# A change to a kernel

A Trainium2 kernel in raw Bass. Each change is traced through the code before it is run; then its result is given, and at the end why.

## The inputs

From the reference program:

~~~python
kernel_name = 'mk_adj_ffn_d1_adj_r2_80bec1'
~~~

The reference program's inputs, by name, type and shape:

~~~text
x: float32 [2048, 512]
adj: float32 [2048, 2048]
L0_gnn_adj_scaling_factor: float32 []
L0_gnn_weight: float32 [512, 512]
L0_gnn_wgt_alpha: float32 []
L0_gnn_act_alpha: float32 []
L0_gnn_act_alpha2: float32 []
L0_ffn_Wr: float32 [512, 16]
L0_ffn_br: float32 [16]
L0_ffn_W1: float32 [16, 512, 512]
L0_ffn_b1: float32 [16, 512]
L0_ffn_g1: float32 [16, 512]
L0_ffn_be1: float32 [16, 512]
L0_ffn_W2: float32 [16, 512, 512]
L0_ffn_b2: float32 [16, 512]
~~~

## The kernel

This version passes the check below. Parts that the changes do not touch are left out, as marked.

~~~python
from contextlib import ExitStack
import numpy as np
import concourse.bass as bass
from concourse import mybir
ALU = mybir.AluOpType
ACT = mybir.ActivationFunctionType
F32 = mybir.dt.float32
F32R = mybir.dt.float32r
I32 = mybir.dt.int32
AX_X = mybir.AxisListType.X
P = 128
N = 2048
D = 512
E = 16
T = N // P
C = D // P
TOP = 2
SLOTS = (TOP * N - E) // P + E
SLOTS += SLOTS % 2
TAB = SLOTS + 6
TQ = 4
STEPS = T // 2
WINDOWS = 2 * (T - TQ)
ROW = D + E
PAGES = 16
BATCHES = ((0, 4), (4, 4), (8, 3), (11, 3), (14, 2))
def transposed_after(t):
    return (2, 3, 5, 6, 9)[t] if t < 5 else 4 * (t - TQ) + 6
def routed_after(t):
    return transposed_after(t) + 1
def added_in(t):
    return (1, 1, 2, 3, 3)[t] if t < 5 else 2 * (t - TQ) + 3
def normed_in(t):
    return t + 1 if t < 5 else 2 * (t - TQ) + 3
def copied_in(t):
# ... lines 36 to 55 stand in the diff
    COLS[_name] = (_at, _at + _w)
    _at += _w
CONSTS = _at
def constants():
    k = np.zeros((P, CONSTS), np.float32)
    p = np.arange(P)
    def put(name, v):
        a, b = COLS[name]
        k[:, a:b] = v
    put("ident", np.eye(P))
    put("tri", p[:, None] < p[None, :])
    put("ones", 1.0)
    put("minus_row", -p[None, :])
    put("iota_page", P * np.arange(E * PAGES)[None, :])
# ... lines 70 to 84 stand in the diff
    put("neg_half", -0.5)
    put("minus_one", -1.0)
    return k
class Chain:
    def __init__(self, eng, sem):
        self.eng, self.sem = eng, sem
        self.base, self.n, self.i, self.per = 0, 0, None, 0
    def link(self, ins):
        self.need(self.mark(ins))
# ... lines 94 to 104 left out
def gnn_moe_program(nc, x, adj_steps, gnn_w, scalars, wr, br, w1, b1, g1, be1, w2, b2, consts, xn_rows, bias_dram, out):
    with ExitStack() as ctx:
        usable = nc.sbuf_usable_end
        first = (nc.sbuf_base + 31) // 32 * 32
        where = [first]
        def place(name, shape, dt):
            size = int(np.prod(shape[1:])) * 4
            t = nc.alloc_sbuf_tensor_at(name, shape, dt, offset=where[0])
            where[0] += (size + 31) // 32 * 32
            assert where[0] <= usable, (name, where[0], usable)
            return t
        def sem(name):
            return ctx.enter_context(nc.semaphore(name))
# ... lines 118 to 125 left out
        two_rows = place("two_rows", [P, P], F32R)
        w_raw = place("w_raw", [P, 2, 2, C * D], F32)
# ... lines 128 to 130 left out
        mv = place("mv", [P, T, 2], F32)
        rstd = place("rstd", [P, T, 2], F32)
        tok_i = place("tok_i", [P, TAB], I32)
        scat_i = place("scat_i", [P, TAB], I32)
# ... lines 135 to 155 stand in the diff
        plan = place("plan", [P, SLOTS // 2], I32)
        begins = place("begins", [P, SLOTS // 2], I32)
        pairs = place("pairs", [P, 1], I32)
        end_fixed = where[0]
        sup = place("sup", [P, T, D], F32R)
# ... lines 161 to 166 stand in the diff
        end_adj = where[0]
        w_int = place("w_int", [P, C * D], F32R)
        x_sb = place("x_sb", [P, T, D], F32)
        hits_at = where[0]
        gw_raw = place("gw_raw", [P, C * D], F32)
        relu_sb = place("relu_sb", [P, 2, D], F32)
        end_hits = where[0]
        xn = place("xn", [P, 2, D], F32)
# ... lines 175 to 178 left out
        where[0] = end_fixed
        w_hi = place("w_hi", [P, 2, 2 * C * D], F32R)
        w_lo = place("w_lo", [P, 2, 2 * C * D], F32R)
        end_w = where[0]
        where[0] = max(end_w, end_adj)
# ... lines 184 to 192 left out
        idx_s = place("idx_s", [P, 1], I32)
        h_stats = place("h_stats", [P, 2, 6], F32)
        h_mv = place("h_mv", [P, 2, 2], F32)
# ... lines 196 to 204 stand in the diff
            return k_sb[:, a:b]
        consts_in = sem("consts_in")
        scalars_in = sem("scalars_in")
# ... lines 208 to 234 left out
        acc_read = sem("acc_read")
        mid_ok = sem("mid_ok")
        mid_rstd = sem("mid_rstd")
        xn_ok = sem("xn_ok")
        xn_tp = sem("xn_tp")
        xn_t_ok = sem("xn_t_ok")
        router_mm = sem("router_mm")
        logits_ok = sem("logits_ok")
        mid_out = [sem(f"mid_out{i}") for i in range(2)]
# ... lines 244 to 249 left out
        dense_ok = sem("dense_ok")
        gates_out = sem("gates_out")
        picked = sem("picked")
        ranks = sem("ranks")
# ... lines 254 to 266 stand in the diff
        raw_in = [sem(f"raw{n}_in") for n in (1, 2)]
        split_hi = [sem(f"split{n}_hi") for n in (1, 2)]
        split_lo = [sem(f"split{n}_lo") for n in (1, 2)]
        gathered = [sem(f"gathered{i}") for i in range(2)]
        x_tp = sem("x_tp")
# ... lines 272 to 288 left out
        def acc_bank(t):
            return ps[:, t if t < TQ else 4 + t % 2, :]
        def side_bank(i):
            return ps[:, 4 + i, :]
        def norm_bank(t):
# ... lines 294 to 303 stand in the diff
            return ps[:, 2 + par, :]
        def ht_ps(par):
            return ps[:, 4 + par, :]
        def y_ps(par):
            return ps[:, 6 + par, :]
# ... lines 309 to 318 left out
        def _(sp):
            sp.dma_start(sc[:, :], scalars).then_inc(scalars_in, 16)
            sp.dma_start(gw_raw[:, :], gnn_w).then_inc(gw_in, 16)
            sp.dma_start(k_sb[:, :], consts).then_inc(consts_in, 16)
# ... lines 323 to 325 left out
            def load_adj(n):
                return sp.dma_start(adj_raw[:, n % 2, :], adj_steps[n * P:(n + 1) * P, :]).then_inc(adj_in[n % 2], 16)
            def give_gates(b):
                t0, n = BATCHES[b]
                sp.wait_ge(dense_ok, b + 1)
                sp.dma_start(xn_rows[t0 * P:(t0 + n) * P, D:ROW].rearrange("(t p) e -> p t e", p=P),
                             dense[:, t0:t0 + n, :]).then_inc(gates_out, 16)
            for n in range(STEPS + WINDOWS):
# ... lines 334 to 342 stand in the diff
            HALF = C * D // 2
            def load_layer(n, e, at, par, ring):
                sp.dma_start(bias_row[n][0:2, ring].bitcast(F32), bias_dram[n, e]).then_inc(raw_in[n], 16)
                for h in range(2):
                    sp.dma_start(w_raw[:, n, par, h * HALF:(h + 1) * HALF],
                                 w_dram[n][at, h * HALF:(h + 1) * HALF]).then_inc(raw_in[n], 16)
            def load_static(n, e):
                if e >= 1:
                    sp.wait_ge(raw_in[n], e * 48)
                if e >= 2:
                    sp.wait_ge(split_lo[n], e - 1)
                load_layer(n, e, slice(e * P, (e + 1) * P), e % 2, slice(e % 4 * D, (e % 4 + 1) * D))
            sp.wait_ge(bias_ok, 1)
            for n in range(2):
                for h, half in enumerate((bias_hi, bias_lo)):
                    sp.dma_start(bias_dram[n, :, h, :], half[32 * n:32 * n + E, :].bitcast(F32)).then_inc(bias_out, 16)
            sp.wait_ge(bias_out, 64)
            sp.wait_ge(bias_zero, 2)
            for n, e in ((0, 0), (1, 0), (0, 1), (1, 1)):
# ... lines 362 to 367 stand in the diff
                    sp.wait_ge(raw_in[n], j * 96 + 48 * ahead)
                    sp.sem_inc(sp_turn, 1)
                    sp.wait_ge(split_lo[n], j * 2 + (ahead - 1))
                    sp.sem_inc(sp_turn, 1)
                    load_layer(n, bass.ds(j * 2 + ahead, 1), bass.ds(j * 2 * P + ahead * P, P), ahead % 2,
# ... lines 373 to 376 left out
        def _(pool):
            own = Chain(pool, pool_own)
# ... lines 379 to 382 left out
            neg_half = const("neg_half")
# ... lines 384 to 386 left out
            for row in bias_row:
                pool.memset(row[:, :].bitcast(F32), 0.0).then_inc(bias_zero, 1)
            neg_half = const("neg_half")
            pool.wait_ge(consts_in, 16)
# ... lines 391 to 396 stand in the diff
            pool.tensor_tensor(rstd[:, :, 0], rstd[:, :, 1], neg_half.to_broadcast([P, T]), ALU.pow).then_inc(x_rstd, 1)
            def tile_rstd(t):
# ... lines 399 to 450 stand in the diff
                    bass.IndirectOffsetOnAxis(ap=tok_i[:, s:s + 1], axis=0)).then_inc(gathered[s % 2], 16)
            for i in range(2):
                pool.wait_ge(mid_out[i], 16 * T)
            pool.wait_ge(gates_out, 16 * len(BATCHES))
# ... lines 455 to 462 stand in the diff
            live = pool.value_load(pairs[0:1, 0:1], min_val=1, max_val=SLOTS // 2)
            def fetch(s):
                pool.wait_ge(gate_ok, s + 4)
                gather(s + 5)
            def slot_rstd(s):
                par = s % 2
                pool.wait_ge(h_var, s + 1)
                pool.tensor_tensor(h_rs[:, par, 0:1], h_rs[:, par, 2:3], neg_half, ALU.pow).then_inc(h_rstd, 1)
# ... lines 471 to 506 left out
        def _(act):
            def hi_step(par, arrived, before):
                act.wait_ge(adj_in[par], arrived)
                if before is not None:
                    act.wait_ge(adj_mm, before + 1)
                act.activation(adj_hi[:, par, :], adj_raw[:, par, :], ACT.Copy, scale=small[:, 0:1]).then_inc(adj_hi_ok, 1)
            def g_hi(t, par):
                act.wait_ge(xq_t, t + 1)
                act.activation(xq_hi[:, par, :], side_bank(par), ACT.Copy, bias=-MAGIC).then_inc(xq_hi_ok, 1)
            def g_relu(t, par):
                act.wait_ge(sup_mm, t + 1)
# ... lines 518 to 530 stand in the diff
            def finish_t(t):
                act.wait_ge(xn_tp, t + 1)
                act.activation(xn_t[:, t % 2, :], norm_bank(t), ACT.Copy).then_inc(xn_t_ok, 1)
            def g_sup(t, par):
                act.wait_ge(sup_round, t + 1)
                act.activation(sup[:, :, :].rearrange("p t d -> p (t d)")[:, bass.ds(t * D, D)], relu_sb[:, par, :],
                               ACT.Copy, bias=-MAGIC).then_inc(sup_ok, 1)
# ... lines 538 to 559 left out
            def gate_exp(b):
                t0, n = BATCHES[b]
                act.wait_ge(gate_d, b + 1)
                act.activation(gates[:, 1, t0:t0 + n], gates[:, 0, t0:t0 + n], ACT.Exp).then_inc(exp_ok, 1)
            for w in range(WINDOWS):
                n = STEPS + w
                hi_step(n % 2, 16 * (n // 2 + 1), n - 1)
                if w == 4:
# ... lines 568 to 579 stand in the diff
                act.activation(w_hi[:, n, par * C * D:(par + 1) * C * D], w_raw[:, n, par, :], ACT.Copy).then_inc(split_hi[n], 1)
            finish_t(T - 2)
            gate_exp(3)
# ... lines 583 to 606 stand in the diff
                act.activation(xt_hi[:, par, :], xt_ps(par), ACT.Copy).then_inc(x_hi_ok, 1)
            def gated(n, par, landed):
                act.wait_ge(mm2, n + 1)
                act.wait_ge(scattered[par], landed)
                act.activation(y_sb[:, par, :], y_ps(par), ACT.Copy, scale=gate[:, bass.ds(n + 1, 1)]).then_inc(y_ok, 1)
            def split_next(n, e, start):
                with act.If(start == 1):
                    at = bass.ds(((e + 1) & 1) * (C * D), C * D)
                    act.wait_ge(raw_in[n], e * 48 + 96)
                    act.activation(w_hi[:, n, at], w_raw[:, n, :, :].rearrange("p a n -> p (a n)")[:, at],
                                   ACT.Copy).then_inc(split_hi[n], 1)
            def slot_gate(s, par, e):
                act.activation(gate[:, s + 1:s + 2] if isinstance(s, int) else gate[:, bass.ds(s + 1, 1)],
                               xg[:, par, bass.ds(e + D, 1)], ACT.Copy).then_inc(gate_ok, 1)
            for i in range(2):
# ... lines 622 to 628 stand in the diff
            slot_gate(1, 1, expert_in(word, 1))
            slot_x_hi(2, 0)
            slot_gate(2, 0, expert_in(word, 2))
            split_next(0, expert_in(word, 1), starts_in(word, 1))
            def slot(s, par, word, landed):
                e_s, e_a = expert_in(word, par), expert_in(word, par + 2)
                act.wait_ge(h_tp, s + 1)
                for c in range(C):
                    ins = act.activation(g_sb[:, par, c * P:(c + 1) * P], ht_ps(par)[:, c * P:(c + 1) * P],
                                         ACT.Gelu, scale=g1_sb[:, bass.ds(e_s * C + c, 1)],
                                         bias=be1_sb[:, bass.ds(e_s * C + c, 1)])
# ... lines 640 to 658 left out
        def _(dve):
            own = Chain(dve, dve_own)
# ... lines 661 to 766 left out
            def split(n, par, ready):
                dve.wait_ge(split_hi[n], ready)
                dve.tensor_tensor(w_lo[:, n, par * C * D:(par + 1) * C * D], w_raw[:, n, par, :],
                                  w_hi[:, n, par * C * D:(par + 1) * C * D].bitcast(F32), ALU.subtract).then_inc(split_lo[n], 1)
# ... lines 771 to 773 left out
            def statistics(t):
                dve.wait_ge(acc_read, t + 1)
                link(dve.bn_stats(stats[:, t % 4, :], x_sb[:, t, :]))
                dve.bn_aggr(mv[:, t, :], stats[:, t % 4, :]).then_inc(mid_ok, 1)
            def add_br(t):
                dve.wait_ge(router_mm, t + 1)
                dve.tensor_tensor(logits[:, t, :], router_ps(t), br_sb[:, :],
                                  ALU.add).then_inc(logits_ok, 1)
            def split_bias():
                dve.wait_ge(bias_in, 32)
                link(dve.tensor_copy(bias_hi[:, :], b_raw[:, :]))
                dve.tensor_tensor(bias_lo[:, :], b_raw[:, :], bias_hi[:, :].bitcast(F32), ALU.subtract).then_inc(bias_ok, 1)
                dve.tensor_copy(two_rows[:, :], const("two_rows").to_broadcast([P, P])).then_inc(rows_ok, 1)
            def add_tile(t):
# ... lines 788 to 798 stand in the diff
                    ins = dve.max(top[:, t, :], logits[:, t, :])
                link(ins)
                dve.tensor_tensor(gates[:, 0, tiles], top[:, tiles, 1], top[:, tiles, 0], ALU.subtract).then_inc(gate_d, 1)
                link(dve.tensor_tensor(cd, own_l, top[:, tiles, 0:TOP].rearrange("p t k -> p k t").unsqueeze(3)
                                       .to_broadcast([P, TOP, n, E]), ALU.is_equal))
                link(dve.scalar_tensor_tensor(flat, flat, -64.0, const("iota_e")[:, 0:TOP * n * E], ALU.mult, ALU.add))
# ... lines 805 to 817 stand in the diff
            def gate_values(b):
                t0, n = BATCHES[b]
                tiles = slice(t0, t0 + n)
                dve.wait_ge(exp_ok, b + 1)
                link(dve.tensor_scalar(gates[:, 2, tiles], gates[:, 1, tiles], 1.0, None, ALU.add))
                link(dve.reciprocal(gates[:, 2, tiles], gates[:, 2, tiles]))
# ... lines 824 to 854 stand in the diff
                    add_tile(first)
                lo_step(w % 2, STEPS + w + 1)
                if w == 4:
                    split_bias()
                if not w % 2 and first is not None:
# ... lines 860 to 863 left out
                    if biased_in(t) == w:
                        add_br(t)
# ... lines 866 to 893 stand in the diff
            for h in range(2):
                ins = dve.tensor_scalar(sel[:, h, :], const("iota_slot_1"), pl[:, 8 + h:9 + h], None, ALU.is_equal)
            ins.then_inc(sel_ok, 1)
            dve.wait_ge(compact_mm, 1)
            dve.tensor_scalar(tok_i[:, :], compact_ps, -1.0, 0.0, ALU.add, ALU.max).then_inc(tok_ok, 1)
# ... lines 899 to 906 stand in the diff
            def slot_stats(s, par):
                dve.wait_ge(mm1, s + 1)
# ... lines 909 to 911 left out
                dve.tensor_scalar(h_rs[:, par, 2:3], h_mv[:, par, 1:2], LN_EPS, None, ALU.add).then_inc(h_var, 1)
            def split_next(n, e, start):
                with dve.If(start == 1):
                    dve.wait_ge(split_hi[n], e + 2)
                    for h in range(2):
                        at = bass.ds(((e + 1) & 1) * (C * D) + h * (C * D // 2), C * D // 2)
# ... lines 918 to 924 left out
            def slot(s, par, word):
                dve.wait_ge(g_hi_ok, s + 1)
                dve.tensor_tensor(gt_lo[:, par, :], g_sb[:, par, :], gt_hi[:, par, :].bitcast(F32),
                                  ALU.subtract).then_inc(g_lo_ok, 1)
# ... lines 929 to 931 left out
                slot_stats(s + 2, par)
                split_next(0, expert_in(word, par + 2), starts_in(word, par + 2))
# ... lines 934 to 940 stand in the diff
            split(1, 0, 1)
            slot_h_hat(0, 0)
# ... lines 943 to 955 left out
        def _(pe):
            ident = const("ident")
            ones = const("ones")
# ... lines 959 to 1027 left out
            def finish_t(t):
                pe.wait_ge(xn_ok, t + 1)
                if t >= 2:
                    pe.wait_ge(xn_t_ok, t - 1)
# ... lines 1032 to 1034 left out
                ins.then_inc(xn_tp, 1)
            def router(t):
                pe.wait_ge(xn_t_ok, t + 1)
                if t >= 2:
                    pe.wait_ge(logits_ok, t - 1)
                for c in range(C):
                    ins = pe.matmul(router_ps(t), xn_t[:, t % 2, c * P:(c + 1) * P],
# ... lines 1042 to 1102 stand in the diff
                for c in range(C):
                    ins = pe.transpose(xt_ps(par)[:, c * P:(c + 1) * P], xg[:, par, c * P:(c + 1) * P], ident)
                ins.then_inc(x_tp, 1)
            def layer(dst, n, par, e, act_hi, act_lo, done):
                pe.matmul(dst, two_rows[:, :], bias_row[n][:, bass.ds((e & 3) * D, D)], start=True, stop=False)
                for c in range(C):
                    at = bass.ds((e & 1) * (C * D) + c * D, D)
# ... lines 1110 to 1130 left out
                layer_1(s + 2, par, e_ahead)
            pe.wait_ge(rows_ok, 1)
            pe.wait_ge(tok_ok, 1)
# ... lines 1134 to 1140 stand in the diff
            layer_1(1, 1, expert_in(word, 1))
            slot(0, 0, None, expert_in(word, 2), 32)
            slot(1, 1, expert_in(word, 0), expert_in(word, 3), 48)
            with pe.Fori(1, SLOTS // 2) as j:
                with pe.If(j < live):
                    before = expert_in(load_plan(pe, j - 1), 1)
# ... lines 1147 to 1152 left out
def kernel(x, adj, L0_gnn_adj_scaling_factor, L0_gnn_weight, L0_gnn_wgt_alpha, L0_gnn_act_alpha, L0_gnn_act_alpha2,
# ... lines 1154 to 1165 left out
    def rows(v):
# ... lines 1167 to 1170 left out
    ins = {
        "x": np.asarray(x),
        "adj_steps": adj_by_step(np.asarray(adj)),
        "gnn_w": chunked(L0_gnn_weight),
        "scalars": rows(scalars),
        "wr": chunked(L0_ffn_Wr),
# ... lines 1177 to 1194 left out
~~~

## The check

Each version is built for the chip and then run in the instruction-level simulator with its race detector on. The run must end, and the outputs must be finite and agree with the reference within bounds. A version can fail by a data race, a semaphore race, a deadlock, NaN or inf, wrong values, a read of memory that it has not written, or a refusal by the build. The simulator fills memory that was never written with NaN and refuses most reads of bytes that still belong to an earlier tile.

## Change 1, to the kernel above

~~~diff
--- before.py
+++ after.py
@@ -36,20 +36,24 @@
     return (2, 3, 4, 4, 6)[t] if t < 5 else 2 * (t - TQ) + 4
 def biased_in(t):
     return (routed_after(t) + 3) // 2
-PICK_IN = (6, 12, 18, 24)
-PLACE_IN = (8, 14, 20)
-RANKS_AFTER = (12, 24, 36)
-TABLE_AFTER = (20, 32, 44)
-EARLY_HITS = 3
-ROUTED_BEFORE = (6, 9, 12, 14, 16)
+PICK_IN = (6, 12, 18)
+CHOOSE_IN = (8, 14, 20)
+FIND_IN = (10, 16, 22)
+RANKS_AFTER = (16, 28, 40)
+TABLE_AFTER = (30, 42)
+HITS_IN = {10: (0, 2), 11: (0, 3), 12: (0, 4), 13: (0, 5), 14: (0, 7), 15: (0, 8),
+           16: (1, 2), 17: (1, 3), 18: (1, 4), 19: (1, 5), 20: (1, 7), 21: (1, 8), 22: (2, 2), 23: (2, 3)}
+ROWS_BEHIND = {8: (0, 0, 4), 9: (0, 4, 8), 11: (1, 0, 4), 12: (1, 4, 8), 14: (2, 0, 6)}
+DENSE_BEHIND = {8: 0, 11: 1, 14: 2}
+NO_WORD = sum((E - 1) * E ** i for i in range(5))
 LN_EPS = 1e-5
 MAGIC = 1.5 * 2.0 ** 23
 PAGE_MAGIC = P * MAGIC
 N_ACT = 15.0
 N_WGT = 7.0
 _WIDTHS = [("ident", P), ("tri", P), ("ones", P), ("minus_row", P), ("iota_page", E * PAGES), ("iota_slot_1", TAB),
-           ("iota_e", TOP * TQ * E), ("token_1", T), ("two_rows", 1), ("dump_row_1", 1), ("count_up", E), ("plan_mask", 5 * E),
-           ("page", 1), ("page_1", 1), ("expert_15", 2), ("page_0", 1), ("first_rank", E),
+           ("iota_e", TOP * TQ * E), ("token_1", T), ("two_rows", 1), ("dump_row_1", 1), ("plan_mask", 5 * E),
+           ("page", 1), ("page_1", 1), ("word_of", 2 * 5), ("begin_of", 2), ("first_rank", E),
            ("neg_half", 1), ("minus_one", 1)]
 COLS, _at = {}, 0
 for _name, _w in _WIDTHS:
@@ -70,15 +74,15 @@
     put("iota_slot_1", np.arange(TAB)[None, :] + 1)
     put("iota_e", np.tile(np.arange(E), TOP * TQ)[None, :])
     put("token_1", P * np.arange(T)[None, :] + p[:, None] + 1)
-    put("count_up", P - 1 - P * PAGES * np.arange(E)[None, :])
     mine = np.stack([p // PAGES, p // PAGES + E // 2], 1)
     before = np.arange(E)[None, None, :] < mine[:, :, None]
     own = np.arange(E)[None, None, :] == mine[:, :, None]
-    put("plan_mask", np.concatenate([before, own, np.ones((P, 1, E))], 1).reshape(P, 5 * E))
+    put("plan_mask", np.concatenate([before, own, np.ones((P, 1, E))], 1).reshape(P, 5 * E) / P)
     put("page", (p % PAGES)[:, None])
     put("page_1", (p % PAGES + 1)[:, None])
-    put("expert_15", mine - (E - 1))
-    put("page_0", (p % PAGES == 0)[:, None])
+    starts = (p % PAGES == 0)[:, None] * (mine < E - 1)
+    put("word_of", np.concatenate([(mine - (E - 1)) * E ** i + starts * (i < 4) * 2 ** (20 + i) for i in range(5)], 1))
+    put("begin_of", (p % PAGES == 0)[:, None] * np.array([1, 2]))
     put("first_rank", (p == 0)[:, None] * P * PAGES * np.arange(E)[None, :])
     put("two_rows", (p < 2)[:, None])
     put("dump_row_1", (N + p + 1)[:, None])
@@ -135,21 +139,24 @@
         gate = place("gate", [P, TAB + 1], F32)
         top = place("top", [P, T, 8], F32)
         mask = place("mask", [P, TOP, T, E], F32)
-        chosen = place("chosen", [P, T, E], F32)
-        so_far = place("so_far", [P, T + 1, E], F32)
+        chosen = place("chosen", [P, T, E], F32R)
+        so_far = place("so_far", [P, T + 1, E], F32R)
         cand = place("cand", [P, TOP * TQ * E], F32)
         low = place("low", [P, TOP, TQ], F32)
         placed = place("placed", [P, 2, TOP, TQ], F32)
-        where_f = place("where_f", [P, 2, TOP, TQ], F32)
+        where_f = place("where_f", [P, 2, 2, TOP, TQ], F32)
         gates = place("gates", [P, 4, T], F32)
         dense = place("dense", [P, T, E], F32)
-        scratch = place("scratch", [P, len(BATCHES), E], F32)
+        scratch = place("scratch", [P, T, E], F32)
+        tri_r = place("tri_r", [P, P], F32R)
+        ones_r = place("ones_r", [P, P], F32R)
+        ident_r = place("ident_r", [P, P], F32R)
+        first_r = place("first_r", [P, E], F32R)
+        tab_rows = place("tab_rows", [P, E * PAGES], F32R)
         tab_sb = place("tab_sb", [P, 2, P], F32)
         sel = place("sel", [P, 2, TAB], F32)
-        slots_f = place("slots_f", [P, 8, TAB], F32)
         dumps = place("dumps", [P, TAB], F32)
-        pages_i = place("pages_i", [P, 2, E], I32)
-        pages_f = place("pages_f", [P, E], F32)
+        pages_f = place("pages_f", [P, 2, E], F32)
         picks = place("picks", [P, 5, E], F32)
         pl = place("pl", [P, 16], F32)
         used_i = place("used_i", [P, 1], I32)
@@ -161,6 +168,7 @@
         adj_raw = place("adj_raw", [P, 2, 2 * D], F32)
         adj_hi = place("adj_hi", [P, 2, 2 * D], F32R)
         adj_lo = place("adj_lo", [P, 2, 2 * D], F32R)
+        xq_at = where[0]
         xq = place("xq", [P, 2, D], F32)
         xq_hi = place("xq_hi", [P, 2, D], F32R)
         xq_lo = place("xq_lo", [P, 2, D], F32R)
@@ -196,9 +204,11 @@
         h_rs = place("h_rs", [P, 2, 4], F32)
         assert where[0] <= hits_at
         where[0] = hits_at
-        hit_val = place("hit_val", [P, 2 * TQ, E * PAGES], F32R)
-        hit_row = place("hit_row", [P, 2 * TQ, P], F32R)
+        hit_sets = [(place("hit_val0", [P, 2 * TQ, E * PAGES], F32R), place("hit_row0", [P, 2 * TQ, P], F32R))]
         assert where[0] <= end_hits
+        where[0] = xq_at
+        hit_sets.append((place("hit_val1", [P, 2 * TQ, E * PAGES], F32R), place("hit_row1", [P, 2 * TQ, P], F32R)))
+        assert where[0] <= end_adj
         ps = ctx.enter_context(nc.psum_tensor("ps", [P, 8, D], F32))
         def const(name):
             a, b = COLS[name]
@@ -254,13 +264,14 @@
         placed_ok = sem("placed_ok")
         hits_ok = sem("hits_ok")
         rows_hit = sem("rows_hit")
+        rows_off = sem("rows_off")
+        rounded = sem("rounded")
+        tab_rows_ok = sem("tab_rows_ok")
         table_mm = sem("table_mm")
         tab_ok = sem("tab_ok")
         sel_ok = sem("sel_ok")
-        pages_ok = sem("pages_ok")
         compact_mm = sem("compact_mm")
         words_mm = sem("words_mm")
-        words_in = sem("words_in")
         tok_ok = sem("tok_ok")
         table_ok = sem("table_ok")
         gate_ok = sem("gate_ok")
@@ -294,10 +305,11 @@
             return ps[:, 6 + t % 2, :]
         def router_ps(t):
             return ps[:, t % 2, 0:E]
-        rank_ps = ps[:, 1, :]
-        table_ps = ps[:, 2:4, 0:P]
-        compact_ps = ps[:, 4, 0:TAB]
-        words_ps = ps[:, 5, 0:2 * TAB]
+        rank_ps = ps[:, 3, :]
+        table_ps = ps[:, 2, 0:E * PAGES]
+        table_t_ps = ps[:, 4:7:2, 0:P]
+        compact_ps = ps[:, 5, 0:TAB]
+        words_ps = ps[:, 7, 0:SLOTS]
         def xt_ps(par):
             return ps[:, par, :]
         def h_ps(par):
@@ -334,9 +346,9 @@
                 if n >= 2:
                     sp.wait_ge(adj_lo_ok, n - 1)
                 load_adj(n)
-                if n == STEPS + 12:
+                if n == STEPS + 14:
                     give_gates(0)
-                if n == STEPS + 18:
+                if n == STEPS + 20:
                     give_gates(1)
             give_gates(2)
             w_dram = (w1, w2)
@@ -362,6 +374,7 @@
                 load_static(n, e)
             give_gates(3)
             give_gates(4)
+            sp.wait_ge(x_tp, 2)
             load_static(0, 2)
             with sp.Fori(1, E // 2 - 1) as j:
                 for n, ahead in ((1, 0), (0, 1), (1, 1), (0, 2)):
@@ -391,6 +404,9 @@
             for h in range(2):
                 pool.dma_start(out[N + h * P // 2:N + (h + 1) * P // 2, :], k_sb[h * P // 2:(h + 1) * P // 2, 0:D]
                                ).then_inc(scattered[h], 16)
+            for dst, name in ((tri_r, "tri"), (ones_r, "ones"), (ident_r, "ident"), (first_r, "first_rank")):
+                ins = pool.tensor_copy(dst[:, :], const(name))
+            ins.then_inc(rounded, 1)
             pool.wait_ge(w_var, 1)
             pool.tensor_tensor(small[:, 13:14], small[:, 12:13], neg_half, ALU.pow).then_inc(w_rstd, 1)
             pool.wait_ge(x_var, 1)
@@ -399,52 +415,39 @@
                 pool.wait_ge(mid_ok, t + 1)
                 own.link(pool.tensor_scalar(rstd[:, t, 1:2], mv[:, t, 1:2], LN_EPS, None, ALU.add))
                 own.link(pool.tensor_tensor(rstd[:, t, 0:1], rstd[:, t, 1:2], neg_half, ALU.pow))
-                pool.tensor_scalar(rstd[:, t, 1:2], mv[:, t, 0:1], rstd[:, t, 0:1], -1.0, ALU.mult, ALU.mult
-                                   ).then_inc(mid_rstd, 1)
+                ins = pool.tensor_scalar(rstd[:, t, 1:2], mv[:, t, 0:1], rstd[:, t, 0:1], -1.0, ALU.mult, ALU.mult)
+                ins.then_inc(mid_rstd, 1)
+            def last_rstd(t):
+                pool.wait_ge(mid_ok, t + 1)
+                own.link(pool.tensor_scalar(rstd[:, t, 1:2], mv[:, t, 1:2], LN_EPS, None, ALU.add))
+                pool.tensor_tensor(rstd[:, t, 0:1], rstd[:, t, 1:2], neg_half, ALU.pow).then_inc(mid_rstd, 1)
             def dense_gates(b):
                 t0, n = BATCHES[b]
+                tiles = slice(t0, t0 + n)
+                first, second = (gates[:, 2 + k, tiles].unsqueeze(2).to_broadcast([P, n, E]) for k in range(2))
                 pool.wait_ge(gate_parts, b + 1)
-                for t in range(t0, t0 + n):
-                    own.link(pool.tensor_scalar(scratch[:, b, :], mask[:, 1, t, :], gates[:, 3, t:t + 1], None, ALU.mult))
-                    own.link(pool.tensor_scalar(dense[:, t, :], mask[:, 0, t, :], gates[:, 2, t:t + 1], None, ALU.mult))
-                    ins = pool.tensor_tensor(dense[:, t, :], dense[:, t, :], scratch[:, b, :], ALU.add)
-                    if t < t0 + n - 1:
-                        own.link(ins)
-                ins.then_inc(dense_ok, 1)
-            for t in range(T):
+                pool.tensor_tensor(scratch[:, tiles, :], mask[:, 1, tiles, :], second, ALU.mult)
+                own.link(pool.tensor_tensor(dense[:, tiles, :], mask[:, 0, tiles, :], first, ALU.mult))
+                pool.tensor_tensor(dense[:, tiles, :], dense[:, tiles, :], scratch[:, tiles, :], ALU.add).then_inc(dense_ok, 1)
+            def row_hits(b, first, last):
+                pool.wait_ge(placed_ok, b + 1)
+                if b >= 2 and not first:
+                    pool.wait_ge(table_mm, b - 1)
+                for j in range(first, last):
+                    ins = pool.tensor_scalar(hit_sets[b % 2][1][:, j, :], const("minus_row"),
+                                             where_f[:, b % 2, 0, j % 2, j // 2:j // 2 + 1], None, ALU.is_equal)
+                if last == 2 * BATCHES[b][1]:
+                    ins.then_inc(rows_hit, 1)
+            for t in range(T - 1):
                 tile_rstd(t)
-                for b, behind in enumerate((6, 9, 12)):
-                    if t == behind:
-                        dense_gates(b)
+                if t in DENSE_BEHIND:
+                    dense_gates(DENSE_BEHIND[t])
+                if t in ROWS_BEHIND:
+                    row_hits(*ROWS_BEHIND[t])
+            last_rstd(T - 1)
+            row_hits(3, 0, 6)
             dense_gates(3)
             dense_gates(4)
-            def make_words():
-                PAIRS = SLOTS // 2
-                e_f, st, split_st, last_e = slots_f[:, 0, :], slots_f[:, 1, :], slots_f[:, 2, :], slots_f[:, 3, :]
-                e_2, e_4, s_2, s_4 = slots_f[:, 4, :], slots_f[:, 5, :], slots_f[:, 6, :], slots_f[:, 7, :]
-                def every_second(v, first, n):
-                    return v[:, first:first + 2 * n].rearrange("p (n two) -> p n two", two=2)[:, :, 0]
-                pool.wait_ge(words_in, 1)
-                own.link(pool.tensor_scalar(e_f, e_f, float(E - 1), None, ALU.add))
-                own.link(pool.tensor_scalar(last_e, e_f, float(E - 1), None, ALU.is_lt))
-                own.link(pool.tensor_tensor(split_st, st, last_e, ALU.mult))
-                def doubled(dst, v, by, n):
-                    own.link(pool.tensor_scalar(last_e[:, 0:n], every_second(v, 1, n), by, None, ALU.mult))
-                    own.link(pool.tensor_tensor(dst[:, 0:n], last_e[:, 0:n], every_second(v, 0, n), ALU.add))
-                def ahead(dst, v, by, n):
-                    own.link(pool.tensor_scalar(last_e[:, 0:n], v[:, 1:n + 1], by, None, ALU.mult))
-                    own.link(pool.tensor_tensor(dst[:, 0:n], last_e[:, 0:n], v[:, 0:n], ALU.add))
-                doubled(s_2, st, 2.0, PAIRS)
-                own.link(pool.tensor_copy(begins[:, :], s_2[:, 0:PAIRS]))
-                doubled(s_2, split_st, 2.0, PAIRS + 1)
-                ahead(s_4, s_2, 4.0, PAIRS)
-                doubled(e_2, e_f, 16.0, PAIRS + 1)
-                ahead(e_4, e_2, 256.0, PAIRS)
-                own.link(pool.tensor_scalar(last_e[:, 0:PAIRS], every_second(e_f, 4, PAIRS), 65536.0, None, ALU.mult))
-                own.link(pool.tensor_tensor(e_4[:, 0:PAIRS], e_4[:, 0:PAIRS], last_e[:, 0:PAIRS], ALU.add))
-                own.link(pool.tensor_scalar(s_4[:, 0:PAIRS], s_4[:, 0:PAIRS], float(1 << 20), None, ALU.mult))
-                own.link(pool.tensor_tensor(e_4[:, 0:PAIRS], e_4[:, 0:PAIRS], s_4[:, 0:PAIRS], ALU.add))
-                pool.tensor_copy(plan[:, :], e_4[:, 0:PAIRS]).then_inc(table_ok, 1)
             def gather(s):
                 return pool.indirect_dma_start(
                     xg[:, s % 2, :], None, xn_rows,
@@ -455,8 +458,7 @@
             pool.wait_ge(tok_ok, 1)
             gather(0)
             gather(1)
-            make_words()
-            pool.wait_ge(table_ok, 2)
+            pool.wait_ge(table_ok, 1)
             for s in range(2, 4):
                 pool.wait_ge(gate_ok, s - 1)
                 gather(s)
@@ -518,13 +520,14 @@
                 if not isinstance(t, int) or t >= 2:
                     act.wait_ge(sup_ok, t - 1)
                 act.activation(relu_sb[:, par, :], side_bank(2 + par), ACT.Relu, scale=small[:, 5:6]).then_inc(relu_ok, 1)
-            def finish_xn(t):
+            def norm_xn(t):
                 act.wait_ge(mid_rstd, t + 1)
                 if t >= 2:
                     act.wait_ge(xn_tp, t - 1)
                     act.wait_ge(mid_out[t % 2], 32 * (t // 2))
                 act.activation(xn[:, t % 2, :], x_sb[:, t, :], ACT.Identity, scale=rstd[:, t, 0:1],
                                bias=rstd[:, t, 1:2]).then_inc(xn_ok, 1)
+            def store_xn(t):
                 act.dma_start(out[t * P:(t + 1) * P, :], x_sb[:, t, :]).then_inc(mid_out[t % 2], 16)
                 act.wait_ge(xn_ok, t + 1)
                 act.dma_start(xn_rows[t * P:(t + 1) * P, 0:D], xn[:, t % 2, :]).then_inc(mid_out[t % 2], 16)
@@ -568,12 +571,13 @@
                     finish_t(2)
                 for t in range(T):
                     if normed_in(t) == w:
-                        finish_xn(t)
+                        norm_xn(t)
+                        store_xn(t)
                 for t in range(T):
                     if copied_in(t) == w and t != 2:
                         finish_t(t)
                 for b in range(3):
-                    if w == PICK_IN[b] + 1:
+                    if w == CHOOSE_IN[b] + 1:
                         gate_exp(b)
             def split(n, par, arrived):
                 act.wait_ge(raw_in[n], arrived)
@@ -583,24 +587,26 @@
             act.wait_ge(adj_mm, STEPS + WINDOWS + 1)
             act.wait_ge(small_in, 64)
             split(0, 0, 48)
-            finish_xn(T - 1)
+            act.wait_ge(acc_read, T)
+            store_xn(T - 1)
             finish_t(T - 1)
             split(0, 1, 96)
             gate_exp(4)
+            act.preload_act_table(ACT.Gelu)
+            act.wait_ge(table_mm, 4)
+            act.activation(tab_rows[:, :], table_ps, ACT.Copy).then_inc(tab_rows_ok, 1)
             t0, n = BATCHES[4]
+            row_set = hit_sets[0][1]
             act.wait_ge(placed_ok, 5)
             for j in range(2 * n):
-                ins = act.activation(hit_row[:, j, :], const("minus_row"), ACT.Square, scale=-1.0,
-                                     bias=where_f[:, 0, j % 2, j // 2:j // 2 + 1])
-            ins.then_inc(rows_hit, 1)
-            act.wait_ge(rows_hit, 1)
-            rows = hit_row[:, 0:2 * n, :].rearrange("p a b -> p (a b)")
+                ins = act.activation(row_set[:, j, :], const("minus_row"), ACT.Square, scale=-1.0,
+                                     bias=where_f[:, 0, 0, j % 2, j // 2:j // 2 + 1])
+            ins.then_inc(rows_off, 1)
+            act.wait_ge(rows_off, 1)
+            rows = row_set[:, 0:2 * n, :].rearrange("p a b -> p (a b)")
             act.activation(rows, rows.bitcast(F32), ACT.Relu, scale=-1.0, bias=const("ones")[:, 0:1]).then_inc(rows_hit, 1)
-            act.preload_act_table(ACT.Gelu)
             act.wait_ge(table_mm, len(BATCHES))
-            act.activation(tab_sb[:, :, :], table_ps, ACT.Copy).then_inc(tab_ok, 1)
-            act.wait_ge(words_mm, 1)
-            act.activation(slots_f[:, 0:2, :].rearrange("p a b -> p (a b)"), words_ps, ACT.Copy).then_inc(words_in, 1)
+            act.activation(tab_sb[:, :, :], table_t_ps, ACT.Copy).then_inc(tab_ok, 1)
             split(1, 0, 48)
             def slot_x_hi(s, par):
                 act.wait_ge(x_tp, s + 1)
@@ -622,7 +628,7 @@
                 act.wait_ge(mid_out[i], 16 * T)
             slot_x_hi(0, 0)
             slot_gate(0, 0, 0)
-            act.wait_ge(table_ok, 2)
+            act.wait_ge(table_ok, 1)
             word = load_plan(act, 0)
             live = act.value_load(pairs[0:1, 0:1], min_val=1, max_val=SLOTS // 2)
             slot_x_hi(1, 1)
@@ -788,11 +794,14 @@
                 dve.wait_ge(adj_mm, STEPS + 1 if t < TQ else STEPS + 1 + 2 * (t - TQ + 1))
                 add_gnn(t)
                 statistics(t)
+            def batch_cand(b):
+                n = BATCHES[b][1]
+                flat = cand[:, 0:TOP * n * E]
+                return flat, flat.rearrange("p (k t e) -> p k t e", k=TOP, e=E), low[:, :, 0:n]
             def pick(b):
                 t0, n = BATCHES[b]
                 tiles = slice(t0, t0 + n)
-                flat = cand[:, 0:TOP * n * E]
-                cd, lw = flat.rearrange("p (k t e) -> p k t e", k=TOP, e=E), low[:, :, 0:n]
+                flat, cd, lw = batch_cand(b)
                 own_l = logits[:, tiles, :].unsqueeze(1).to_broadcast([P, TOP, n, E])
                 dve.wait_ge(logits_ok, t0 + n)
                 for t in range(t0, t0 + n):
@@ -805,13 +814,18 @@
                 link(dve.tensor_reduce(lw, cd, AX_X, ALU.min))
                 link(dve.tensor_tensor(mask[:, 0, tiles, :], cd[:, 0], lw[:, 0].unsqueeze(2).to_broadcast([P, n, E]),
                                        ALU.is_equal))
+            def choose(b):
+                t0, n = BATCHES[b]
+                tiles = slice(t0, t0 + n)
+                flat, cd, lw = batch_cand(b)
                 link(dve.scalar_tensor_tensor(cd[:, 1], mask[:, 0, tiles, :], 128.0, cd[:, 1], ALU.mult, ALU.add))
                 link(dve.tensor_reduce(lw[:, 1], cd[:, 1], AX_X, ALU.min))
                 link(dve.tensor_tensor(mask[:, 1, tiles, :], cd[:, 1], lw[:, 1].unsqueeze(2).to_broadcast([P, n, E]),
                                        ALU.is_equal))
                 link(dve.tensor_tensor(chosen[:, tiles, :], mask[:, 0, tiles, :], mask[:, 1, tiles, :], ALU.add))
                 for t in range(t0, t0 + n):
-                    ins = dve.tensor_tensor(so_far[:, t + 1, :], so_far[:, t, :], chosen[:, t, :], ALU.add)
+                    ins = dve.tensor_tensor(so_far[:, t + 1, :], so_far[:, t, :].bitcast(F32), chosen[:, t, :].bitcast(F32),
+                                            ALU.add)
                     if t < t0 + n - 1:
                         link(ins)
                 ins.then_inc(picked, 1)
@@ -824,31 +838,46 @@
                 dve.tensor_tensor(gates[:, 3, tiles], gates[:, 1, tiles], gates[:, 2, tiles], ALU.mult).then_inc(gate_parts, 1)
             def find(b):
                 t0, n = BATCHES[b]
-                cd = cand[:, 0:TOP * n * E].rearrange("p (k t e) -> p k t e", k=TOP, e=E)
+                flat, cd, lw = batch_cand(b)
+                at = where_f[:, b % 2]
                 dve.wait_ge(ranks, b + 1)
+                if b >= 2:
+                    dve.wait_ge(rows_hit, b - 1)
                 link(dve.tensor_tensor(cd, mask[:, :, t0:t0 + n, :],
                                        rank_ps[:, 0:n * E].rearrange("p (t e) -> p t e", e=E).unsqueeze(1)
                                        .to_broadcast([P, TOP, n, E]), ALU.mult))
                 link(dve.tensor_reduce(placed[:, 0, :, 0:n], cd, AX_X, ALU.add))
                 link(dve.tensor_scalar(placed[:, 1, :, 0:n], placed[:, 0, :, 0:n], 0.5 - P // 2, PAGE_MAGIC, ALU.add, ALU.add))
-                dve.tensor_scalar(where_f[:, 1, :, 0:n], placed[:, 1, :, 0:n], PAGE_MAGIC, None, ALU.subtract)
-                dve.scalar_tensor_tensor(where_f[:, 0, :, 0:n], placed[:, 1, :, 0:n], PAGE_MAGIC, placed[:, 0, :, 0:n],
+                dve.tensor_scalar(at[:, 1, :, 0:n], placed[:, 1, :, 0:n], PAGE_MAGIC, None, ALU.subtract)
+                dve.scalar_tensor_tensor(at[:, 0, :, 0:n], placed[:, 1, :, 0:n], PAGE_MAGIC, placed[:, 0, :, 0:n],
                                          ALU.subtract, ALU.subtract).then_inc(placed_ok, 1)
-                dve.wait_ge(placed_ok, b + 1)
-            def hits(b, first, last, rows):
+            def val_hits(b, first, last):
                 t0, n = BATCHES[b]
-                if b and not first:
-                    dve.wait_ge(table_mm, b)
+                if not first:
+                    dve.wait_ge(placed_ok, b + 1)
+                    if b >= 2:
+                        dve.wait_ge(table_mm, b - 1)
                 for j in range(first, last):
                     i, k = j // 2, j % 2
-                    if rows:
-                        dve.tensor_scalar(hit_row[:, j, :], const("minus_row"), where_f[:, 0, k, i:i + 1], None, ALU.is_equal)
-                    ins = dve.tensor_scalar(hit_val[:, j, :], const("iota_page"), where_f[:, 1, k, i:i + 1],
+                    ins = dve.tensor_scalar(hit_sets[b % 2][0][:, j, :], const("iota_page"), where_f[:, b % 2, 1, k, i:i + 1],
                                             const("token_1")[:, t0 + i:t0 + i + 1], ALU.is_equal, ALU.mult)
                 if last == 2 * n:
                     ins.then_inc(hits_ok, 1)
+            def norm_last(t):
+                dve.wait_ge(mid_rstd, t + 1)
+                dve.wait_ge(xn_tp, t - 1)
+                dve.wait_ge(mid_out[t % 2], 32 * (t // 2))
+                dve.tensor_scalar(xn[:, t % 2, :], x_sb[:, t, :], mv[:, t, 0:1], rstd[:, t, 0:1], ALU.subtract, ALU.mult
+                                  ).then_inc(xn_ok, 1)
+            def split_piece(n, par, piece, ready):
+                at = slice(par * C * D + piece * D, par * C * D + (piece + 1) * D)
+                dve.wait_ge(split_hi[n], ready)
+                ins = dve.tensor_tensor(w_lo[:, n, at], w_raw[:, n, par, piece * D:(piece + 1) * D],
+                                        w_hi[:, n, at].bitcast(F32), ALU.subtract)
+                if piece == C - 1:
+                    ins.then_inc(split_lo[n], 1)
             dve.memset(top[:, :, :], 0.0)
-            link(dve.tensor_copy(so_far[:, 0, :], const("first_rank")))
+            link(dve.tensor_scalar(so_far[:, 0, :], const("first_rank"), 0.0, None, ALU.mult))
             for w in range(WINDOWS):
                 first, *others = [t for t in range(T) if added_in(t) == w] or [None]
                 if w % 2 and first is not None:
@@ -866,28 +895,34 @@
                 for b in range(3):
                     if w == PICK_IN[b]:
                         pick(b)
-                    if w == PLACE_IN[b]:
+                    if w == CHOOSE_IN[b]:
+                        choose(b)
+                    if w == FIND_IN[b]:
                         find(b)
                         gate_values(b)
-                        hits(b, 0, EARLY_HITS, True)
-                    if w == PLACE_IN[b] + 2:
-                        hits(b, EARLY_HITS, 2 * BATCHES[b][1], True)
+                if w in HITS_IN:
+                    b, last = HITS_IN[w]
+                    val_hits(b, HITS_IN[w - 1][1] if w - 1 in HITS_IN and HITS_IN[w - 1][0] == b else 0, last)
             pick(3)
+            choose(3)
             add_tile(T - 1)
             find(3)
+            norm_last(T - 1)
             gate_values(3)
             add_br(T - 2)
-            hits(3, 0, 2 * BATCHES[3][1], True)
+            val_hits(2, 3, 6)
+            val_hits(3, 0, 6)
             add_br(T - 1)
             pick(4)
+            choose(4)
             gate_values(4)
+            split_piece(0, 0, 0, 1)
             find(4)
-            hits(4, 0, 2 * BATCHES[4][1], False)
-            link(dve.tensor_tensor(pages_i[:, 0, :], rank_ps[:, P:P + E], const("count_up"), ALU.add))
-            link(dve.tensor_scalar(pages_i[:, 1, :], pages_i[:, 0, :], 7, None, ALU.arith_shift_right))
-            link(dve.tensor_scalar(pages_f[:, :], pages_i[:, 1, :], 1, None, ALU.max))
+            val_hits(4, 0, 4)
+            link(dve.tensor_scalar(pages_f[:, 0, :], rank_ps[:, P:P + E], P // 2 - 0.5, PAGE_MAGIC, ALU.add, ALU.add))
+            link(dve.tensor_scalar(pages_f[:, 1, :], pages_f[:, 0, :], PAGE_MAGIC, float(P), ALU.subtract, ALU.max))
             link(dve.tensor_tensor(picks[:, :, :], const("plan_mask").rearrange("p (a e) -> p a e", e=E),
-                                   pages_f[:, :].unsqueeze(1).to_broadcast([P, 5, E]), ALU.mult))
+                                   pages_f[:, 1, :].unsqueeze(1).to_broadcast([P, 5, E]), ALU.mult))
             link(dve.tensor_reduce(pl[:, 0:5], picks[:, :, :], AX_X, ALU.add))
             link(dve.tensor_scalar(pl[:, 6:8], pl[:, 2:4], const("page"), None, ALU.is_gt))
             link(dve.scalar_tensor_tensor(pl[:, 8:10], pl[:, 0:2], const("page_1"), pl[:, 6:8], ALU.add, ALU.mult))
@@ -899,8 +934,12 @@
             link(dve.tensor_scalar(dumps[:, :], compact_ps, 0.0, const("dump_row_1"), ALU.is_equal, ALU.mult))
             dve.scalar_tensor_tensor(scat_i[:, :], compact_ps, -1.0, dumps[:, :], ALU.add, ALU.add)
             link(dve.tensor_scalar(used_i[:, :], pl[:, 4:5], 1.0, None, ALU.add))
-            dve.tensor_scalar(pairs[:, :], used_i[:, :], 1, None, ALU.arith_shift_right).then_inc(table_ok, 1)
-            split(0, 0, 1)
+            dve.tensor_scalar(pairs[:, :], used_i[:, :], 1, None, ALU.arith_shift_right)
+            dve.wait_ge(words_mm, 1)
+            dve.tensor_scalar(begins[:, :], words_ps[:, SLOTS // 2:SLOTS], 0.0, None, ALU.add)
+            dve.tensor_scalar(plan[:, :], words_ps[:, 0:SLOTS // 2], float(NO_WORD), None, ALU.add).then_inc(table_ok, 1)
+            for piece in range(1, C):
+                split_piece(0, 0, piece, 1)
             def slot_x_lo(s, par):
                 dve.wait_ge(x_hi_ok, s + 1)
                 dve.tensor_tensor(xt_lo[:, par, :], xt_ps(par), xt_hi[:, par, :].bitcast(F32), ALU.subtract).then_inc(x_lo_ok, 1)
@@ -934,7 +973,7 @@
             slot_x_lo(0, 0)
             split(0, 1, 2)
             slot_x_lo(1, 1)
-            dve.wait_ge(table_ok, 2)
+            dve.wait_ge(table_ok, 1)
             word = load_plan(dve, 0)
             live = dve.value_load(pairs[0:1, 0:1], min_val=1, max_val=SLOTS // 2)
             slot_stats(0, 0)
@@ -1042,61 +1081,77 @@
                                     wr_sb[:, c * E:(c + 1) * E], start=c == 0, stop=c == C - 1)
                 ins.then_inc(router_mm, 1)
             tri = const("tri")
-            def router_shared(t):
-                if t % 2:
-                    ranked = 4 if t == T - 1 else sum(RANKS_AFTER[b] < routed_after(t) for b in range(3))
-                    if ranked:
-                        pe.wait_ge(placed_ok, ranked)
-                router(t)
             def rank(b):
                 t0, n = BATCHES[b]
+                at = rank_ps[:, 0:n * E]
+                first = first_r[:, :].unsqueeze(1).to_broadcast([P, n, E])
                 pe.wait_ge(picked, b + 1)
-                pe.wait_ge(logits_ok, ROUTED_BEFORE[b])
-                at = rank_ps[:, 0:n * E]
-                pe.matmul(at, tri, chosen[:, t0:t0 + n, :].rearrange("p t e -> p (t e)"), start=True, stop=False)
-                ins = pe.matmul(at, ones, so_far[:, t0:t0 + n, :].rearrange("p t e -> p (t e)"), start=False, stop=True)
+                pe.wait_ge(placed_ok, b)
+                pe.matmul(at.rearrange("p (t e) -> p t e", e=E), ones_r[:, :], first, start=True, stop=False)
+                pe.matmul(at, tri_r[:, :], chosen[:, t0:t0 + n, :].rearrange("p t e -> p (t e)"), start=False, stop=False)
+                ins = pe.matmul(at, ones_r[:, :], so_far[:, t0:t0 + n, :].rearrange("p t e -> p (t e)"), start=False, stop=True)
                 if t0 + n == T:
-                    ins = pe.matmul(rank_ps[:, P:P + E], ones, so_far[:, T, :], start=True, stop=True)
+                    ins = pe.matmul(rank_ps[:, P:P + E], ones_r[:, :], so_far[:, T, :], start=True, stop=True)
                 ins.then_inc(ranks, 1)
             def table(b):
-                n = BATCHES[b][1]
+                val, row = hit_sets[b % 2]
                 pe.wait_ge(hits_ok, b + 1)
-                if b == 4:
-                    pe.wait_ge(rows_hit, 2)
+                pe.wait_ge(rows_hit, b + 1)
+                for j in range(2 * BATCHES[b][1]):
+                    ins = pe.matmul(table_ps, row[:, j, :], val[:, j, :], start=b == 0 and j == 0,
+                                    stop=b == 3 and j == 2 * BATCHES[3][1] - 1)
+                ins.then_inc(table_mm, 1)
+            def last_table():
+                val, row = hit_sets[0]
+                n = BATCHES[4][1]
+                for h in range(2):
+                    pe.matmul(table_t_ps[:, h, :], tab_rows[:, h * P:(h + 1) * P], ident_r[:, :], start=True, stop=False)
+                pe.wait_ge(hits_ok, 5)
+                pe.wait_ge(rows_hit, 5)
                 for j in range(2 * n):
                     for h in range(2):
-                        ins = pe.matmul(table_ps[:, h, :], hit_val[:, j, h * P:(h + 1) * P], hit_row[:, j, :],
-                                        start=b == 0 and j == 0, stop=b == len(BATCHES) - 1 and j == 2 * n - 1)
+                        ins = pe.matmul(table_t_ps[:, h, :], val[:, j, h * P:(h + 1) * P], row[:, j, :],
+                                        start=False, stop=j == 2 * n - 1)
                 ins.then_inc(table_mm, 1)
+            pe.wait_ge(rounded, 1)
             pe.wait_ge(small_in, 64)
             for hs in range(2 * WINDOWS):
                 half_step(hs)
                 for t in range(T - 1):
                     if routed_after(t) == hs:
-                        router_shared(t)
+                        router(t)
                 for t in range(T - 1):
                     if transposed_after(t) == hs:
                         finish_t(t)
                 for b in range(3):
                     if RANKS_AFTER[b] == hs:
                         rank(b)
+                for b in range(2):
                     if TABLE_AFTER[b] == hs:
                         table(b)
             rank(3)
             finish_t(T - 1)
-            router_shared(T - 1)
+            router(T - 1)
+            table(2)
             table(3)
             rank(4)
-            table(4)
+            pe.wait_ge(tab_rows_ok, 1)
+            pe.wait_ge(acc_read, T)
+            pe.wait_ge(xn_t_ok, T)
+            last_table()
             pe.wait_ge(tab_ok, 1)
             pe.wait_ge(sel_ok, 1)
             for h in range(2):
                 ins = pe.matmul(compact_ps, tab_sb[:, h, :], sel[:, h, :], start=h == 0, stop=h == 1)
             ins.then_inc(compact_mm, 1)
-            for i, rows in enumerate((const("expert_15"), const("page_0").to_broadcast([P, 2]))):
-                for h in range(2):
-                    ins = pe.matmul(words_ps[:, i * TAB:(i + 1) * TAB], rows[:, h:h + 1].to_broadcast([P, P]), sel[:, h, :],
-                                    start=h == 0, stop=h == 1)
+            PAIRS = SLOTS // 2
+            for at, name, count in ((0, "word_of", 5), (PAIRS, "begin_of", 2)):
+                for i in range(count):
+                    for h in range(2):
+                        col = 2 * i + h if name == "word_of" else i
+                        ins = pe.matmul(words_ps[:, at:at + PAIRS], const(name)[:, col:col + 1].to_broadcast([P, P]),
+                                        sel[:, h, i:i + 2 * PAIRS].rearrange("p (n two) -> p n two", two=2)[:, :, 0],
+                                        start=i == 0 and h == 0, stop=i == count - 1 and h == 1)
             ins.then_inc(words_mm, 1)
             def rows_t(s, par, landed):
                 pe.wait_ge(gathered[par], landed)
@@ -1134,7 +1189,7 @@
             rows_t(0, 0, 16)
             rows_t(1, 1, 16)
             layer_1(0, 0, 0)
-            pe.wait_ge(table_ok, 2)
+            pe.wait_ge(table_ok, 1)
             word = load_plan(pe, 0)
             live = pe.value_load(pairs[0:1, 0:1], min_val=1, max_val=SLOTS // 2)
             rows_t(2, 0, 32)
~~~

### Trace

1. Diff in order.
 - Constants: new PICK_IN, CHOOSE_IN, FIND_IN, RANKS_AFTER, TABLE_AFTER, HITS_IN. `plan_mask` is divided by P; `word_of` and `begin_of` are new.
 - Placement: f32r copies, `tab_rows`, `where_f` doubled by parity. A second hit set sits at `xq_at`.
 - Semaphores `rows_off`, `rounded`, `tab_rows_ok` added; `pages_ok`, `words_in` dropped.
 - PSUM: rank bank 3, table 2, transposed table 4 and 6, compact 5, words 7.
 - SP: gates given later; wait on `x_tp` 2.
 - Pool: rounding copies, `last_rstd`, batched `dense_gates`, `row_hits`; `make_words` gone.
 - ACT: `finish_xn` becomes `norm_xn` plus `store_xn`; tile 15 only stored. `tab_rows` copy added, words copy dropped.
 - DVE: `choose`, `val_hits`, `norm_last`, `split_piece`, plan written from PSUM.
 - PE: three-matmul rank, row-major table, `last_table`, interleaved words.

2. Does the second hit set fit, and is its memory dead? `hit_val1` takes 8·256·4 = 8192 B and `hit_row1` 8·128·4 = 4096 B. The three xq buffers are 3·4096 = 12288 B, so the set fits exactly. Pool writes it only after `placed_ok` 2, which follows `ranks` 2 from PE; DVE first writes it at w = 16, after `find(1)`. `hit_val1` also lies under `w_lo` layer 1 parity 1. DVE writes that half only after `compact_mm`, which PE issues after `table(3)`. Closed.

3. `split_piece(0, 0, 0, 1)` writes over `adj_raw` early. It waits for `split_hi[0]` 1, and ACT gives that after `act.wait_ge(adj_mm, STEPS + WINDOWS + 1)`. The adjacency readers are finished by then.

4. Can the window schedule lock?
 - Batch 0: choose at w 8, rank at hs 16 (window 8), find at w 10, last value hit at w 15, table at hs 30 (window 15). Pool's second row group sits behind tile 9, which DVE adds at w 13.
 - Batch 1: choose 14, rank hs 28, find 16, last hit 21, table hs 42 (window 21). The tile added at w 21 is 13, whose wait is 9+20 = 29, met by window 20.
 - Batch 2: choose 20, rank hs 40, find 22; `gate_exp(2)` at w 21.
 - Pool at t = 14 needs mid_ok 15 (w 23) and placed_ok 3 (w 22). `find(4)` needs rows_hit 3, which Pool gives there.
 No cycle appears in the printed lines.

5. `rows_hit` has two producers, Pool four times and ACT once. Could ACT's increment stand in for Pool's? ACT first waits `table_mm` 4, and `table(3)` waits `rows_hit` 4. The fifth increment is therefore ordered after the four.

6. PSUM. Bank 3 held tile 3's accumulator, added at w 3, before rank at window 8. Bank 2 keeps the table from hs 30 under a single start at b = 0, j = 0. `last_table` in banks 4 and 6, and later banks 5 and 7, come behind `acc_read` T and `xn_t_ok` T. Rank's accumulate group uses start once, and the separate totals columns start only in the last batch, after the first group of that bank has ended. The PSUM page of the Trainium skill says a start clears bits and not data, so the finished ranks survive.

7. Values. Page count: a total of 1 gives 64.5, rounding to 128; 128 gives 191.5, rounding to 128; 0 gives 0, raised to 128. Multiplying by 1/P restores pages. The base in `so_far` is now zero and the first rank enters by its own matmul, while the totals need no base. An empty slot in the plan sums to 0 plus NO_WORD, meaning expert 15 five times. Correct.

8. Tile 15's normalization moves to DVE while its stores stay on ACT. DVE waits `dve.wait_ge(mid_out[t % 2], 32 * (t // 2))`, so `mid_out[1]` ≥ 224. Tiles 1, 3, …, 13 add two DMAs of 16 each, 7·32 = 224, so exactly all of them are meant. Can another increment reach the count first?

9. ACT runs `act.wait_ge(acc_read, T)` and then `store_xn(T - 1)`, whose first line issues `out[...]` from `x_sb[:, t, :]` with `.then_inc(mid_out[t % 2], 16)`. The `xn_ok` wait comes only after that line, so it guards the second DMA alone. The first DMA can therefore add 16 to `mid_out[1]` before or during DVE's wait.

10. Is tile 13 known to be complete before that DMA? ACT's last wait on `mid_out[1]` was in `norm_xn(13)`, for 192, before tile 13's two DMAs. `norm_xn(14)` waits on `mid_out[0]`. The old `finish_xn(15)` waited `mid_out[1]` ≥ 224 on ACT ahead of its DMA; `norm_xn(15)` is no longer called and that wait left ACT with it. The printed waits between are `adj_mm`, `small_in`, `raw_in`, `acc_read`, `xn_tp` and `gate_d`; none counts tile 13's stores.

11. Can `acc_read` 16 be had before `norm_last`? DVE runs `add_tile(T - 1)`, whose `statistics` itself needs `acc_read` 16, then `find(3)`, and only then `norm_last`. So ACT may be released earlier. Start at 192: tile 13's DMAs and the early engine completions of tile 15's output DMA can together give 224, while tile 13's row store, with its read of `xn[:, 1]`, is still in flight. The DMA page of the Trainium skill warns that DMAs sharing a semaphore can fill one another's count, and that completion is not FIFO per issuing engine. The wait can be met by different increments, and tile 13's row store may still be reading what DVE overwrites.

12. Remaining: `mid_out` totals still reach 16·T for Pool. `xn_ok`'s sixteenth increment comes from DVE after `xn_tp` 14, itself after ACT's first fourteen; ACT's fifteenth is a lesser question beside step 11. SP's `x_tp` wait needs only the first two gathers, so it opens.

13. The certain weakness is the count on `mid_out[1]`: an unordered increment from tile 15's store against DVE's wait for tile 13's. The loose overwrite of `xn` follows from it, so the semaphore report is expected first. Banks, values and schedule hold as traced.

Verdict before the run: it fails with a semaphore race (chance of passing: 13 in 100).

### Result

The version failed with a semaphore race.

~~~text
SemaphoreRace: Activation (I-2401) increments semaphore 142:mid_out1 from 224 to 240 and is not ordered after DVE (I-3732)'s wait for it >= 224, which can be met by Activation (I-2372) (incremented it to 208), Activation (I-2374) (incremented it to 224) and also by Activation (I-2374) (incremented it to 224) and this update: on hardware the wait may pass after either.
~~~

## Trying a fix

Steps 10 and 11 found this fault. I-2401 is tile 15's output store, taking `mid_out1` from 224 to 240. I-2372 and I-2374 are tile 13's two stores, giving 208 and 224. I-3732 is the wait in `norm_last`. The lost ACT wait for 224 must precede `store_xn(T - 1)`.

~~~diff
--- before.py
+++ after.py
@@ -589,4 +589,5 @@
             split(0, 0, 48)
             act.wait_ge(acc_read, T)
+            act.wait_ge(mid_out[(T - 1) % 2], 32 * ((T - 1) // 2))
             store_xn(T - 1)
             finish_t(T - 1)
~~~

Tile 15's first store is now ordered after all fourteen increments that make 224, so the increment to 240 comes after those that DVE's wait counts. ACT issued all seven odd tiles' stores in the windows, so the new wait opens without DVE and adds no cycle. Totals stay at 256, and no space is used. The remaining risk is a second fault in this wide change, in memory reuse or the plan words, that the first one hid. Chance of passing: 76 in 100.

The patched version passed the check.

The run confirms that 224 now stands for tile 13's stores when tile 15's output store adds its 16; the patched version was not run on a chip. The patch cures the fault and leaves tile 15's normalization on DVE. The returned wait is not the only order that the rule allows, so "must" says too much: a wait of ACT for `xn_ok` 16 ahead of the first DMA would order its increment after DVE's wait. It gives up the chance to issue that output store while tile 13's stores are in flight. `finish_t(T - 1)` already needed `xn` from DVE, itself behind 224.

## Why change 1 failed

An increment that a wait did not count is safe when it is ordered after the wait, or after the increments that the wait counted. The patch supplies the second order. Before the change ACT's own wait in `finish_xn(15)` supplied it. The message names the missing order. The DMA page of the Trainium skill gives the reason: where two DMAs in flight share a semaphore, the later one's early engine completions can fill the count. On a chip the early pass could let DVE overwrite `xn[:, 1]` during tile 13's row store; not run.

The trace in hindsight. Steps 8 to 11 decided it and hold: the 224 that means tile 13's stores, the unguarded first DMA of `store_xn(T - 1)`, and the wait that left ACT. Step 10's list of waits leaves out `adj_in`, `mid_rstd` and `xn_ok`, none of which counts tile 13's stores. The message confirms the extra increment; it does not show the overwrite of `xn` in step 11, which stays not run. Step 12 left the order of the fifteenth and sixteenth `xn_ok` increments open, and the patched version, which changes nothing in that count, drew no report there. Step 2's claim that the xq memory is dead rests partly on left-out lines, and the patched version passed with the same placement.

To carry over. When a computation moves to another engine but its DMAs stay behind, check that the old engine's semaphore wait did not also hold back its next DMA on that semaphore; that DMA's increment must still be ordered after the moved wait or after the increments that the wait counts.
